# A change to a kernel

A Trainium2 kernel in Tile for eight cores. Each change is traced through the code before it is run; then its result is given, and at the end why.

## The reference

~~~python
import numpy as np
import jax
import jax.numpy as jnp
def _softmax(x, axis=-1):
    return jax.nn.softmax(x, axis=axis)
def _gelu(x):
    return jax.nn.gelu(x, approximate=True)
def _silu(x):
    return jax.nn.silu(x)
def _sigmoid(x):
    return jax.nn.sigmoid(x)
def _layernorm(x, axis=-1, eps=1e-05):
    m = jnp.mean(x, axis=axis, keepdims=True)
    v = jnp.var(x, axis=axis, keepdims=True)
    return (x - m) / jnp.sqrt(v + eps)
def _scatter_add(tgt, idx, src, axis=0):
    return tgt.at[idx].add(src)
def _segment_sum(src, seg, n):
    return jax.ops.segment_sum(src, seg, n)
kernel_name = 'mk_cond_seq_d1_seqx_r4_6c8ee7'
def setup_float32(seed: int=0):
    np.random.seed(seed)
    _w = jnp.asarray
    def _rec_inputs():
        import jax
        import jax.numpy as jnp
        _rk = jax.random.key(0)
        x = 1.648e-05 + 1 * jax.random.normal(jax.random.fold_in(_rk, 1), (32, 256, 288), jnp.float32)
        _lenS = 256 - jax.random.randint(jax.random.fold_in(_rk, 7), (32,), 0, max(1, 256 // 4) + 1, jnp.int32)
        _lenS2 = 256 - jax.random.randint(jax.random.fold_in(_rk, 8), (32,), 0, max(1, 256 // 4) + 1, jnp.int32)
        cond_1152 = 0.00914911 + 1.00357 * jax.random.normal(jax.random.fold_in(_rk, 11), (32, 288), jnp.float32)
        return (x, cond_1152)
    x, cond_1152 = _rec_inputs()
    def _L0_cond_setup():
        import jax, jax.numpy as jnp
        import numpy as np
        B, L, C = (8, 256, 288)
        H = 16
        D = C // H
        FF = int(C * 4.0)
        EPS = 1e-06
        def _layernorm(x):
            mu = jnp.mean(x, axis=-1, keepdims=True)
            var = jnp.mean(jnp.square(x - mu), axis=-1, keepdims=True)
            return (x - mu) * jax.lax.rsqrt(var + EPS)
        def _modulate(x, shift, scale):
            return x * (1.0 + scale) + shift
        def _attention(h, W_qkv, b_qkv, W_proj, b_proj):
            b, l, c = h.shape
            qkv = h @ W_qkv + b_qkv
            qkv = qkv.reshape(b, l, 3, H, D)
            q, k, v = (qkv[:, :, 0], qkv[:, :, 1], qkv[:, :, 2])
            scale = D ** (-0.5)
            scores = jnp.einsum('blhd,bmhd->bhlm', q * scale, k)
            attn = jax.nn.softmax(scores, axis=-1)
            o = jnp.einsum('bhlm,bmhd->blhd', attn, v).reshape(b, l, c)
            return o @ W_proj + b_proj
        key = jax.random.key(0)
        ks = jax.random.split(key, 12)
        s = 0.02
        return {'x': jax.random.normal(ks[0], (B, L, C), jnp.float32), 'c': jax.random.normal(ks[1], (B, 1, C), jnp.float32), 'W_qkv': jax.random.normal(ks[2], (C, 3 * C), jnp.float32) * s, 'b_qkv': jnp.zeros((3 * C,), jnp.float32), 'W_proj': jax.random.normal(ks[3], (C, C), jnp.float32) * s, 'b_proj': jnp.zeros((C,), jnp.float32), 'W_fc1': jax.random.normal(ks[4], (C, FF), jnp.float32) * s, 'b_fc1': jnp.zeros((FF,), jnp.float32), 'W_fc2': jax.random.normal(ks[5], (FF, C), jnp.float32) * s, 'b_fc2': jnp.zeros((C,), jnp.float32), 'W_ada': jax.random.normal(ks[6], (C, 6 * C), jnp.float32) * s, 'b_ada': jnp.zeros((6 * C,), jnp.float32)}
    _L0_cond_all = _L0_cond_setup()
    _L0_cond_in = {k: v for k, v in _L0_cond_all.items() if k in ('W_qkv', 'b_qkv', 'W_proj', 'b_proj', 'W_fc1', 'b_fc1', 'W_fc2', 'b_fc2', 'W_ada', 'b_ada')}
    del _L0_cond_all
    return {'x': x, 'cond_1152': cond_1152, 'L0_cond_W_qkv': _L0_cond_in['W_qkv'], 'L0_cond_b_qkv': _L0_cond_in['b_qkv'], 'L0_cond_W_proj': _L0_cond_in['W_proj'], 'L0_cond_b_proj': _L0_cond_in['b_proj'], 'L0_cond_W_fc1': _L0_cond_in['W_fc1'], 'L0_cond_b_fc1': _L0_cond_in['b_fc1'], 'L0_cond_W_fc2': _L0_cond_in['W_fc2'], 'L0_cond_b_fc2': _L0_cond_in['b_fc2'], 'L0_cond_W_ada': _L0_cond_in['W_ada'], 'L0_cond_b_ada': _L0_cond_in['b_ada']}
def reference_float32(x, cond_1152, L0_cond_W_qkv, L0_cond_b_qkv, L0_cond_W_proj, L0_cond_b_proj, L0_cond_W_fc1, L0_cond_b_fc1, L0_cond_W_fc2, L0_cond_b_fc2, L0_cond_W_ada, L0_cond_b_ada):
    import jax
    import jax.numpy as jnp
    def _L0_cond_ref(x, c, W_qkv, b_qkv, W_proj, b_proj, W_fc1, b_fc1, W_fc2, b_fc2, W_ada, b_ada):
        import jax, jax.numpy as jnp
        import numpy as np
        B, L, C = (8, 256, 288)
        H = 16
        D = C // H
        FF = int(C * 4.0)
        EPS = 1e-06
        def _layernorm(x):
            mu = jnp.mean(x, axis=-1, keepdims=True)
            var = jnp.mean(jnp.square(x - mu), axis=-1, keepdims=True)
            return (x - mu) * jax.lax.rsqrt(var + EPS)
        def _modulate(x, shift, scale):
            return x * (1.0 + scale) + shift
        def _attention(h, W_qkv, b_qkv, W_proj, b_proj):
            b, l, c = h.shape
            qkv = h @ W_qkv + b_qkv
            qkv = qkv.reshape(b, l, 3, H, D)
            q, k, v = (qkv[:, :, 0], qkv[:, :, 1], qkv[:, :, 2])
            scale = D ** (-0.5)
            scores = jnp.einsum('blhd,bmhd->bhlm', q * scale, k)
            attn = jax.nn.softmax(scores, axis=-1)
            o = jnp.einsum('bhlm,bmhd->blhd', attn, v).reshape(b, l, c)
            return o @ W_proj + b_proj
        ada = jax.nn.silu(c) @ W_ada + b_ada
        shift_msa, scale_msa, gate_msa, shift_mlp, scale_mlp, gate_mlp = jnp.split(ada, 6, axis=-1)
        h = _modulate(_layernorm(x), shift_msa, scale_msa)
        x = x + gate_msa * _attention(h, W_qkv, b_qkv, W_proj, b_proj)
        h = _modulate(_layernorm(x), shift_mlp, scale_mlp)
        mlp = jax.nn.gelu(h @ W_fc1 + b_fc1, approximate=True) @ W_fc2 + b_fc2
        x = x + gate_mlp * mlp
        return x
    x = _L0_cond_ref(x, cond_1152[:, None, :], L0_cond_W_qkv, L0_cond_b_qkv, L0_cond_W_proj, L0_cond_b_proj, L0_cond_W_fc1, L0_cond_b_fc1, L0_cond_W_fc2, L0_cond_b_fc2, L0_cond_W_ada, L0_cond_b_ada)
    return x
_drawn_inputs = setup_float32
def setup_float32(seed=0):
    import zlib
    import numpy as np
    out = dict(_drawn_inputs(seed))
    spreads = {'L0_cond_b_qkv': (0.0, 0.8),
     'L0_cond_b_proj': (0.0, 0.36),
     'L0_cond_b_fc1': (0.0, 0.8),
     'L0_cond_b_fc2': (0.0, 0.362),
     'L0_cond_b_ada': (0.0, 0.397)}
    factors = {'L0_cond_W_qkv': 8.0, 'L0_cond_W_proj': 5.523}
    for name, (base, spread) in spreads.items():
        noise = np.random.default_rng([zlib.crc32(name.encode()), seed]).standard_normal(out[name].shape)
        drawn = base * np.exp(spread * noise) if base else spread * noise
        out[name] = jnp.asarray(drawn.astype(out[name].dtype))
    for name, factor in factors.items():
        out[name] = (out[name] * factor).astype(out[name].dtype)
    return out
def setup_inputs():
    return {k: jnp.asarray(v).astype(jnp.bfloat16) for k, v in setup_float32(0).items()}
def reference(**inputs):
    out = reference_float32(**{k: v.astype(jnp.float32) for k, v in inputs.items()})
    return jax.tree.map(lambda v: v.astype(jnp.bfloat16), out)
~~~

## The kernel

This version passes the check below.

~~~python
from concourse import mybir
import concourse.bass as bass
from concourse.libnrt import ArmIdentity
from concourse.kernels.custom_comms.operand import get_peer_info
ET = mybir.EngineType
AF = mybir.ActivationFunctionType
ALU = mybir.AluOpType
BF = mybir.dt.bfloat16
F32 = mybir.dt.float32
NB = 4
C = 288
H = 16
D = 18
FF = 1152
NC_ARMS = 128
SHIFT = 40.0
RC_LO, RC_HI = 1e-30, 1e25
PIECES = [(0, 0, 2), (1, 0, 2), (2, 0, 2), (3, 0, 1), (3, 1, 2)]
def input_shard_spec():
    sh = ("core_a", "core_b", "hbm")
    return {"x": (sh, None, None), "cond_1152": (sh, None)}
def kernel(tc, ins, outs):
    nc = tc.nc
    x, cond = ins["x"], ins["cond_1152"]
    wqkv_d, bqkv_d = ins["L0_cond_W_qkv"], ins["L0_cond_b_qkv"]
    wproj_d, bproj_d = ins["L0_cond_W_proj"], ins["L0_cond_b_proj"]
    wfc1_d, bfc1_d = ins["L0_cond_W_fc1"], ins["L0_cond_b_fc1"]
    wfc2_d, bfc2_d = ins["L0_cond_W_fc2"], ins["L0_cond_b_fc2"]
    wada_d, bada_d = ins["L0_cond_W_ada"], ins["L0_cond_b_ada"]
    out = outs[0]
    by_logical = {a.logical: a for a in (ArmIdentity(k, n=NC_ARMS) for k in range(NC_ARMS))}
    PSUM = bass.MemoryType.PSUM
    with (
        tc.tile_pool(name="const", bufs=1) as cp,
        tc.tile_pool(name="work", bufs=2) as wp,
        tc.tile_pool(name="small", bufs=4) as sp,
        tc.tile_pool(name="dram", bufs=1, space=bass.MemoryType.DRAM) as dp,
        tc.tile_pool(name="sps", bufs=3, space=PSUM) as sps,
        tc.tile_pool(name="wps", bufs=2, space=PSUM) as wps,
    ):
        cin = cp.tile([4, C], BF, name="cin")
        xt = [cp.tile([128, 2, C], BF, name=f"xt{b}") for b in range(NB)]
        wada = cp.tile([97, 3, 6 * C], BF, name="wada")
        wqkv = cp.tile([128, 3, 3 * C], BF, name="wqkv")
        wpad = cp.tile([128, 3, 2, H, 32], BF, name="wpad")
        wproj = cp.tile([97, 3, C], BF, name="wproj")
        wfc1 = cp.tile([128, 3, FF], BF, name="wfc1")
        wfc2 = cp.tile([128, 9, C], BF, name="wfc2")
        qkb = cp.tile([128, 4, 2, 1], BF, name="qkb")
        bvb = cp.tile([128, C], BF, name="bvb")
        bf1b = cp.tile([128, 9], BF, name="bf1b")
        bf1 = cp.tile([128, 9], F32, name="bf1")
        bf2 = cp.tile([128, C], BF, name="bf2")
        warm = cp.tile([128, 512], BF, name="warm")
        ident = cp.tile([128, 128], BF, name="ident")
        mhalf = cp.tile([128, 2, 1], F32, name="mhalf")
        csT = cp.tile([97, 3, 4], BF, name="csT")
        adaT = cp.tile([128, 4, 3, 4], F32, name="adaT")
        grow = cp.tile([4, 2, C], BF, name="grow")
        gdram = dp.tile([4, 2, C], BF, name="gdram")
        gbc = cp.tile([128, NB, 2, C], BF, name="gbc")
        wpj = cp.tile([97, NB, 3, C], BF, name="wpj")
        hT = [cp.tile([128, 3, 256], BF, name=f"hT{b}") for b in range(NB)]
        h2T = [cp.tile([128, 3, 512], BF, name=f"h2T{p}") for p in range(2)]
        oT = [cp.tile([97, 3, 256], BF, name=f"oT{b}") for b in range(NB)]
        vt = [cp.tile([128, 2, H, D + 1], BF, name=f"vt{b}") for b in range(NB)]
        x2 = [cp.tile([128, 2, C], BF, name=f"x2{b}") for b in range(NB)]
        mine = [cp.tile([128, 2, C], BF, name=f"mine{b}") for b in range(NB)]
        rcall = cp.tile([128, NB, 2, H, 1], F32, name="rcall")
        ones = cp.tile([128, 1], F32, name="ones")
        every = [cp.tile([128, 7, j1 - j0, C], BF, name=f"every{b}_{j0}") for b, j0, j1 in PIECES]
        q0, q1 = nc.sync, nc.scalar
        def rows(w, p):
            return w.rearrange("(k p) n -> p k n", p=p)
        def load_split(dst, w):
            q0.dma_start(out=dst[:, 0:2, :], in_=rows(w[0:256, :], 128))
            for i in range(4):
                q0.dma_start(out=dst[32 * i:32 * i + 32, 2, :], in_=w[256:288, :])
        q1.dma_start(out=xt[0][:], in_=x[0].rearrange("(p j) c -> p j c", j=2))
        q0.dma_start(out=cin[:], in_=cond[:, :])
        q0.dma_start(out=wada[0:96, :, 0:2 * C], in_=rows(wada_d, 96)[:, :, 0:2 * C])
        q0.dma_start(out=wada[96:97, 2, :], in_=bada_d[None, :])
        load_split(wqkv, wqkv_d)
        nc.vector.memset(qkb[:], 0.0)
        for h in range(4):
            for s in range(2):
                q1.dma_start(out=qkb[32 * h:32 * h + D, :, s, 0],
                             in_=bqkv_d[s * C:(s + 1) * C].rearrange("(g h d) -> h d g", g=4, h=4)[h])
        for b in range(1, NB):
            q0.dma_start(out=xt[b][:], in_=x[b].rearrange("(p j) c -> p j c", j=2))
        q0.dma_start(out=bvb[:], in_=bqkv_d[2 * C:3 * C].partition_broadcast(128))
        q0.dma_start(out=wada[0:96, :, 2 * C:6 * C], in_=rows(wada_d, 96)[:, :, 2 * C:6 * C])
        q0.dma_start(out=wproj[0:96, :, :], in_=rows(wproj_d, 96))
        q0.dma_start(out=wproj[96:97, 2, :], in_=bproj_d[None, :])
        load_split(wfc1, wfc1_d)
        q0.dma_start(out=bf1b[:], in_=bfc1_d.rearrange("(f p) -> p f", p=128))
        q0.dma_start(out=wfc2[:], in_=rows(wfc2_d, 128))
        q0.dma_start(out=bf2[:], in_=bfc2_d[:].partition_broadcast(128))
        nc.vector.memset(warm[:], 0.0)
        nc.vector.memset(mhalf[:], -0.5)
        nc.vector.memset(ones[:], 1.0)
        nc.vector.memset(csT[96:97, 2, :], 1.0)
        nc.gpsimd.memset(ident[:], 0.0)
        nc.gpsimd.affine_select(
            out=ident[:], in_=ident[:], pattern=[[-1, 128]], compare_op=ALU.not_equal,
            fill=1.0, base=0, channel_multiplier=1,
        )
        def kk(k):
            return 97 if k == 2 else 96
        with (
            tc.collective(replica_groups=[list(range(8))], shared_outs=[e[:] for e in every], sems=len(PIECES)) as cc,
            tc.manual_schedule(engines={ET.PE, ET.Activation, ET.DVE, ET.Pool}),
        ):
            def warmup(n):
                ps = sps.tile([128, 2, 512], F32, name="ss")
                for _ in range(n):
                    nc.tensor.matmul(ps[:, 0], warm[:, 0:128], warm[:], start=True, stop=True)
            def cond_prep():
                th = sp.tile([4, C], F32, name="th")
                nc.scalar.activation(th[:], cin[:], AF.Tanh, scale=0.5)
                nc.vector.tensor_scalar(th[:], th[:], 1.0, 0.5, op0=ALU.add, op1=ALU.mult)
                cs = sp.tile([4, C], BF, name="cs")
                nc.vector.tensor_tensor(cs[:], th[:], cin[:], op=ALU.mult)
                ctp = wps.tile([96, 3, 4], BF, name="wk")
                for k in range(3):
                    nc.tensor.transpose(ctp[:, k, :], cs[:, k * 96:(k + 1) * 96], ident[0:4, 0:4])
                nc.vector.tensor_copy(csT[0:96, :, :], ctp[:])
            def ada_vec(slot, v):
                aps = wps.tile([128, 3, 4], F32, name="wk")
                spans = [(0, 128, 0, 0), (0, 128, 1, 128)] + [(32 * i, 32, 2, 256) for i in range(4)]
                for p0, m, ck, col in spans:
                    for k in range(3):
                        nc.tensor.matmul(
                            aps[p0:p0 + m, ck, :], wada[0:kk(k), k, v * C + col:v * C + col + m],
                            csT[0:kk(k), k, :], start=k == 0, stop=k == 2)
                nc.vector.tensor_scalar(adaT[:, slot], aps[:], 1.0 if slot % 2 else 0.0, None, op0=ALU.add)
            def gates():
                for gi, v in ((0, 2), (1, 5)):
                    ps = wps.tile([4, C], F32, name="wk")
                    for k in range(3):
                        nc.tensor.matmul(ps[:], csT[0:kk(k), k, :], wada[0:kk(k), k, v * C:(v + 1) * C],
                                         start=k == 0, stop=k == 2)
                    nc.vector.tensor_copy(grow[:, gi, :], ps[:])
                nc.sync.dma_start(out=gdram[:], in_=grow[:])
                nc.sync.dma_start(out=gbc[:].rearrange("p b g c -> p (b g c)"),
                                  in_=gdram[:].rearrange("b g c -> (b g c)").partition_broadcast(128))
            def fold_proj(b):
                for k in range(3):
                    nc.gpsimd.tensor_tensor(wpj[0:kk(k), b, k, :], wproj[0:kk(k), k, :],
                                            gbc[0:kk(k), b, 0, :], op=ALU.mult)
            def ln_stats(src, on_dve):
                xn = wp.tile([128, 2, 384], BF, name="xn", bufs=3)
                mv = sp.tile([128, 2, 2], F32, name="mv")
                rs = sp.tile([128, 2, 1], F32, name="rs")
                nm = sp.tile([128, 2, 1], F32, name="nm")
                for j in range(2):
                    st = sp.tile([128, 6], F32, name="st")
                    nc.vector.bn_stats(st[:], src[:, j, :])
                    nc.vector.bn_aggr(mv[:, j], st[:])
                nc.gpsimd.tensor_scalar(rs[:], mv[:, :, 1:2], 1e-6, None, op0=ALU.add)
                nc.gpsimd.tensor_tensor(rs[:], rs[:], mhalf[:], op=ALU.pow)
                if not on_dve:
                    nc.gpsimd.tensor_tensor(nm[:], mv[:, :, 0:1], rs[:], op=ALU.mult)
                    nc.gpsimd.tensor_scalar(nm[:], nm[:], -1.0, None, op0=ALU.mult)
                for j in range(2):
                    for o, i in ((xn[:, j, 0:256], src[:, j, 0:256]),
                                 (xn[:, j, 256:384].rearrange("p (r c) -> p r c", r=4),
                                  src[:, j, None, 256:288].to_broadcast([128, 4, 32]))):
                        if on_dve:
                            nc.vector.tensor_scalar(o, i, mv[:, j, 0:1], rs[:, j], op0=ALU.subtract, op1=ALU.mult)
                        else:
                            nc.gpsimd.tensor_scalar(o, i, rs[:, j], nm[:, j], op0=ALU.mult, op1=ALU.add)
                return xn
            def ln_transpose(xn, dst, b, s_sh, s_sc, ev):
                tp = wps.tile([128, 3, 256], BF, name="wk")
                for k in range(3):
                    for j in range(2):
                        nc.tensor.transpose(tp[:, k, j * 128:(j + 1) * 128], xn[:, j, k * 128:(k + 1) * 128], ident[:])
                for k in range(3):
                    if ev[k] == "a":
                        nc.scalar.activation(dst[:, k], tp[:, k, :], AF.Identity,
                                             bias=adaT[:, s_sh, k, b:b + 1], scale=adaT[:, s_sc, k, b:b + 1])
                    else:
                        nc.vector.tensor_scalar(dst[:, k], tp[:, k, :], adaT[:, s_sc, k, b:b + 1],
                                                adaT[:, s_sh, k, b:b + 1], op0=ALU.mult, op1=ALU.add)
            def h2view(b):
                return h2T[b // 2][:, :, (b % 2) * 256:(b % 2) * 256 + 256]
            def pad_weights():
                for k in range(3):
                    for s in range(2):
                        w = wqkv[:, k, s * C:s * C + 32]
                        win = bass.AP(w.tensor, w.offset, [list(w.ap[0]), [D, H], [1, 32]])
                        nc.vector.tensor_copy(wpad[:, k, s], win)
            def wcols(s, g):
                return slice(4 * g, 4 * g + 4)
            def qk_pair(b, g0, qk):
                pss = [wps.tile([128, 2, 256], F32, name="wk") for _ in range(2)]
                for s in range(2):
                    for i in range(2):
                        g = g0 + i
                        r = 32 * g
                        nc.tensor.matmul(
                            pss[i][:, s, :], wpad[r:r + 32, 2, s, 4 * g:4 * g + 4].rearrange("p h d -> p (h d)"),
                            hT[b][r:r + 32, 2, :], start=True, stop=False)
                    for i in range(2):
                        g = g0 + i
                        for k in range(2):
                            nc.tensor.matmul(
                                pss[i][:, s, :], wpad[:, k, s, 4 * g:4 * g + 4].rearrange("p h d -> p (h d)"),
                                hT[b][:, k, :], start=False, stop=k == 1)
                for i in range(2):
                    g = g0 + i
                    nc.vector.tensor_tensor(qk[:, g], pss[i][:], qkb[:, g].to_broadcast([128, 2, 256]), op=ALU.add)
            def v_proj(b):
                pss = [wps.tile([128, C], F32, name="wk") for _ in range(2)]
                for j in range(2):
                    r = 32 * j
                    nc.tensor.matmul(pss[j][:], hT[b][r:r + 32, 2, j * 128:(j + 1) * 128],
                                     wqkv[r:r + 32, 2, 2 * C:3 * C], start=True, stop=False)
                for j in range(2):
                    for k in range(2):
                        nc.tensor.matmul(pss[j][:], hT[b][:, k, j * 128:(j + 1) * 128],
                                         wqkv[:, k, 2 * C:3 * C], start=False, stop=k == 1)
                    nc.vector.tensor_tensor(
                        vt[b][:, j, :, 0:D], pss[j][:].rearrange("p (h d) -> p h d", h=H),
                        bvb[:].rearrange("p (h d) -> p h d", h=H), op=ALU.add)
            def score_group(qk, pt, g):
                sss = [sps.tile([128, 2, 2, 256], F32, name="ss") for _ in range(2)]
                for kt in range(2):
                    for i in range(4):
                        r = 32 * i
                        nc.tensor.matmul(
                            sss[i // 2][:, i % 2, kt, :], qk[r:r + D, g, 1, kt * 128:(kt + 1) * 128],
                            qk[r:r + D, g, 0, :], start=True, stop=True)
                for i in range(2):
                    h0 = 4 * g + 2 * i
                    nc.scalar.activation(pt[:, h0:h0 + 2], sss[i][:], AF.Exp, bias=-SHIFT, scale=D ** -0.5)
            def pv(b, j, pt, osb):
                ops = wps.tile([128, H, D + 1], F32, name="wk")
                for h in range(H):
                    for kt in range(2):
                        nc.tensor.matmul(
                            ops[:, h, :], pt[:, h, kt, j * 128:(j + 1) * 128], vt[b][:, kt, h, :],
                            start=kt == 0, stop=kt == 1)
                rc = rcall[:, b, j]
                nc.vector.reciprocal(rc, ops[:, :, D:D + 1])
                nc.vector.tensor_tensor(
                    osb[:, j, :].rearrange("p (h d) -> p h d", h=H), ops[:, :, 0:D],
                    rc.to_broadcast([128, H, D]), op=ALU.mult)
            def o_transpose(b, osb):
                tp = wps.tile([96, 3, 256], BF, name="wk")
                for k in range(3):
                    for j in range(2):
                        nc.tensor.transpose(tp[:, k, j * 128:(j + 1) * 128], osb[:, j, k * 96:(k + 1) * 96], ident[:])
                nc.vector.tensor_copy(oT[b][0:96, :, :], tp[:])
            def proj(b):
                for j in range(2):
                    ps = wps.tile([128, C], F32, name="wk")
                    for k in range(3):
                        nc.tensor.matmul(
                            ps[:], oT[b][0:kk(k), k, j * 128:(j + 1) * 128],
                            wpj[0:kk(k), b, k, :], start=k == 0, stop=k == 2)
                    nc.vector.tensor_tensor(x2[b][:, j, :], ps[:], xt[b][:, j, :], op=ALU.add)
            def unsafe_count():
                lim = sp.tile([128, NB * 2 * H], F32, name="lim")
                cnt = sp.tile([128, 1], F32, name="cnt")
                rcf = rcall[:].rearrange("p b j h o -> p (b j h o)")
                nc.vector.tensor_scalar(lim[:], rcf, RC_LO, RC_HI, op0=ALU.max, op1=ALU.min)
                nc.vector.scalar_tensor_tensor(lim[:], lim[:], 1.0, rcf, op0=ALU.mult, op1=ALU.not_equal,
                                               accum_out=cnt[:])
                ps = wps.tile([1, 1], F32, name="wk")
                nc.tensor.matmul(ps[:], cnt[:], ones[:], start=True, stop=True)
                flag = sp.tile([1, 1], mybir.dt.int32, name="flag")
                nc.vector.tensor_copy(flag[:], ps[:])
                return nc.values_load(flag[0:1, 0:1], min_val=0, max_val=NB * 2 * H * 128,
                                      skip_runtime_bounds_check_because="a count of tile elements")
            def exact_batch(b):
                qk = wp.tile([128, 4, 2, 256], BF, name="qk")
                qk_pair(b, 0, qk)
                qk_pair(b, 2, qk)
                pt = wp.tile([128, H, 2, 256], BF, name="pt")
                for h in range(H):
                    r, g = 32 * (h % 4), h // 4
                    for j in range(2):
                        ps = wps.tile([128, 256], F32, name="wk")
                        nc.tensor.matmul(ps[:], qk[r:r + D, g, 0, j * 128:(j + 1) * 128], qk[r:r + D, g, 1, :],
                                         start=True, stop=True)
                        mx = sp.tile([128, 1], F32, name="mx")
                        nc.vector.tensor_reduce(mx[:], ps[:], axis=mybir.AxisListType.X, op=ALU.max)
                        nc.vector.tensor_scalar(mx[:], mx[:], -(D ** -0.5), None, op0=ALU.mult)
                        pr = wp.tile([128, 256], BF, name="pr")
                        nc.scalar.activation(pr[:], ps[:], AF.Exp, bias=mx[:], scale=D ** -0.5)
                        tp = wps.tile([128, 2, 128], BF, name="wk")
                        for kt in range(2):
                            nc.tensor.transpose(tp[:, kt, :], pr[:, kt * 128:(kt + 1) * 128], ident[:])
                        nc.vector.tensor_copy(pt[:, h, :, j * 128:(j + 1) * 128], tp[:])
                ob = wp.tile([128, 2, C], BF, name="osb")
                pv(b, 0, pt, ob)
                pv(b, 1, pt, ob)
                o_transpose(b, ob)
                proj(b)
                ln_transpose(ln_stats(x2[b], True), h2view(b), b, 2, 3, "ddd")
            def fc1_quad(p, f0, n, gl):
                pss = [sps.tile([128, 2, 512], F32, name="ss") for _ in range((n + 1) // 2)]
                for f in range(f0, f0 + n):
                    i = f - f0
                    for k in range(2):
                        nc.tensor.matmul(pss[i // 2][:, i % 2], wfc1[:, k, f * 128:(f + 1) * 128], h2T[p][:, k, :],
                                         start=k == 0, stop=False)
                for f in range(f0, f0 + n):
                    i = f - f0
                    r = 32 * i
                    nc.tensor.matmul(pss[i // 2][:, i % 2], wfc1[r:r + 32, 2, f * 128:(f + 1) * 128],
                                     h2T[p][r:r + 32, 2, :], start=False, stop=True)
                for f in range(f0, f0 + n):
                    i = f - f0
                    nc.scalar.activation(gl[:, f, :], pss[i // 2][:, i % 2], AF.Gelu_apprx_tanh, bias=bf1[:, f:f + 1])
            def fc2_tile(b, j, gl):
                t0 = (b % 2) * 256 + j * 128
                ps = wps.tile([128, C], F32, name="wk")
                for f in range(9):
                    nc.tensor.matmul(ps[:], gl[:, f, t0:t0 + 128], wfc2[:, f, :], start=f == 0, stop=f == 8)
                tmp = wp.tile([128, C], BF, name="tmp")
                nc.vector.tensor_tensor(tmp[:], ps[:], bf2[:], op=ALU.add)
                tm2 = wp.tile([128, C], BF, name="tm2")
                nc.vector.tensor_tensor(tm2[:], tmp[:], gbc[:, b, 1, :], op=ALU.mult)
                nc.vector.tensor_tensor(mine[b][:, j, :], tm2[:], x2[b][:, j, :], op=ALU.add)
            def exchange(i):
                b, j0, j1 = PIECES[i]
                orows = out.rearrange("(r b) (p j) c -> b p r j c", b=NB, j=2)[b][:, :, j0:j1]
                mv_ = mine[b][:, j0:j1]
                for arm in tc.SwitchCoreId([ET.Pool, ET.SP], n=NC_ARMS):
                    rank = arm.logical % 8
                    base = arm.logical - rank
                    if rank:
                        info = get_peer_info(arm.pa, by_logical[base].pa)
                        cc.remote_dma(
                            every[i][:, rank - 1], mv_,
                            remote_sem=cc.sems[i], pid=info.peer_pid, routing_id=info.peer_routing_id,
                            dma_engine_mask=info.peer_dma_mask)
                    else:
                        total = sum(
                            bin(get_peer_info(by_logical[base + r].pa, arm.pa).peer_dma_mask).count("1")
                            for r in range(1, 8))
                        nc.sync.dma_start(out=orows[:, 0], in_=mv_)
                        if i == 0:
                            cc.wait_entry_barrier(synchronizes=[e[:] for e in every])
                        cc.wait_inc(cc.sems[i], total, acquire=[every[i][:]])
                        nc.sync.dma_start(out=orows[:, 1:8], in_=every[i][:])
            warmup(8)
            xns = [None] * NB
            xns[0] = ln_stats(xt[0], True)
            cond_prep()
            ada_vec(1, 1)
            ada_vec(0, 0)
            ln_transpose(xns[0], hT[0], 0, 0, 1, "ada")
            for b in range(NB):
                nc.gpsimd.memset(vt[b][:, :, :, D:D + 1], 1.0)
            pad_weights()
            qks = [wp.tile([128, 4, 2, 256], BF, name="qk")]
            qk_pair(0, 0, qks[0])
            xns[1] = ln_stats(xt[1], False)
            pts, osb = [], None
            for b in range(NB):
                pt = wp.tile([128, H, 2, 256], BF, name="pt")
                pts.append(pt)
                qk = qks[b]
                if b + 1 < NB:
                    qks.append(wp.tile([128, 4, 2, 256], BF, name="qk"))
                for g in range(4):
                    score_group(qk, pt, g)
                    if g == 0:
                        if b == 0:
                            qk_pair(0, 2, qk)
                            ln_transpose(xns[1], hT[1], 1, 0, 1, "ddd")
                        v_proj(b)
                        if b:
                            osb = wp.tile([128, 2, C], BF, name="osb")
                            pv(b - 1, 0, pts[b - 1], osb)
                            if b + 2 < NB:
                                xns[b + 2] = ln_stats(xt[b + 2], False)
                        else:
                            xns[2] = ln_stats(xt[2], False)
                    elif g == 1:
                        if b:
                            pv(b - 1, 1, pts[b - 1], osb)
                            if b + 2 < NB:
                                ln_transpose(xns[b + 2], hT[b + 2], b + 2, 0, 1, "ddd")
                            if b == 3:
                                xns[0] = ln_stats(x2[0], False)
                                xns[1] = ln_stats(x2[1], False)
                        else:
                            gates()
                            ada_vec(3, 4)
                            ada_vec(2, 3)
                            nc.gpsimd.memset(oT[0][96:97, 2, :], 1.0)
                            nc.gpsimd.memset(oT[1][96:97, 2, :], 1.0)
                            nc.gpsimd.memset(oT[2][96:97, 2, :], 1.0)
                            nc.gpsimd.memset(oT[3][96:97, 2, :], 1.0)
                            nc.vector.tensor_copy(bf1[:], bf1b[:])
                    elif g == 2:
                        if b + 1 < NB:
                            qk_pair(b + 1, 0, qks[b + 1])
                        if b:
                            o_transpose(b - 1, osb)
                        else:
                            ln_transpose(xns[2], hT[2], 2, 0, 1, "ddd")
                            fold_proj(0)
                            fold_proj(1)
                        if b == 3:
                            ln_transpose(xns[0], h2view(0), 0, 2, 3, "ddd")
                    elif g == 3:
                        if b:
                            proj(b - 1)
                        if b + 1 < NB:
                            qk_pair(b + 1, 2, qks[b + 1])
                        if b == 1:
                            fold_proj(2)
                            fold_proj(3)
                        if b == 3:
                            ln_transpose(xns[1], h2view(1), 1, 2, 3, "ddd")
            gls = [wp.tile([128, 9, 512], BF, name="gl") for _ in range(2)]
            osb = wp.tile([128, 2, C], BF, name="osb")
            xns[2] = ln_stats(x2[2], False)
            fc1_quad(0, 0, 4, gls[0])
            pv(3, 0, pts[3], osb)
            pv(3, 1, pts[3], osb)
            fc1_quad(0, 4, 4, gls[0])
            o_transpose(3, osb)
            ln_transpose(xns[2], h2view(2), 2, 2, 3, "ddd")
            fc1_quad(0, 8, 1, gls[0])
            proj(3)
            xns[3] = ln_stats(x2[3], True)
            ln_transpose(xns[3], h2view(3), 3, 2, 3, "ddd")
            with tc.If(unsafe_count() > 0):
                for b in range(NB):
                    exact_batch(b)
                fc1_quad(0, 0, 4, gls[0])
                fc1_quad(0, 4, 4, gls[0])
                fc1_quad(0, 8, 1, gls[0])
            for b in range(2):
                for j in range(2):
                    fc2_tile(b, j, gls[0])
                exchange(b)
            fc1_quad(1, 0, 4, gls[1])
            fc1_quad(1, 4, 4, gls[1])
            fc1_quad(1, 8, 1, gls[1])
            fc2_tile(2, 0, gls[1])
            fc2_tile(2, 1, gls[1])
            exchange(2)
            fc2_tile(3, 0, gls[1])
            exchange(3)
            fc2_tile(3, 1, gls[1])
            exchange(4)
~~~

## The check

Each version is built for the chip and then run in the instruction-level simulator with its race detector on. The run must end, and the outputs must be finite and agree with the reference within bounds. A version can fail by a data race, a semaphore race, a deadlock, NaN or inf, wrong values, a read of memory that it has not written, or a refusal by the build. The simulator fills memory that was never written with NaN and refuses most reads of bytes that still belong to an earlier tile. Tile gives a tile its slot at its first write; tiles of one tag take their slots in the order in which the code first writes them, while other ready work may be reordered; a deadlock over slots is found when the kernel is built. The race detector takes semaphore waits and drains, with what follows from them, as order. Queue order serves between TensorE's matmuls and transposes, except in the row-tile case below; on another engine it does not order a compute instruction's write after an earlier compute instruction's read, whatever the distance. It also counts as data races, when nothing orders them, two engines on one PSUM bank and 32-partition quadrant, reads included; two matmuls from different row tiles of one tiling mode into one bank and quadrant; and two Pool instructions in which different Q7 cores both read or both write the same 16 partitions, the cores being counted from each operand's start partition. A wait on an engine's compute instruction covers its earlier compute instructions. Most reads of SBUF or PSUM bytes last written under another tensor's name are refused, padding included.

## Change 1, to the kernel above

~~~diff
--- before.py
+++ after.py
@@ -13,7 +13,7 @@
 D = 18
 FF = 1152
 NC_ARMS = 128
-SHIFT = 40.0
+SHIFT = 400.0
 RC_LO, RC_HI = 1e-30, 1e25
 PIECES = [(0, 0, 2), (1, 0, 2), (2, 0, 2), (3, 0, 1), (3, 1, 2)]
 def input_shard_spec():
~~~

### Trace

1. The diff has one hunk. `SHIFT = 40.0` becomes `SHIFT = 400.0`. Its one use is `AF.Exp, bias=-SHIFT, scale=D ** -0.5` in `score_group`, which writes `pt`. No tile, tag, shape, bank, semaphore or index changes.

2. Size of the scores. `W_qkv` has spread 0.02 × 8 = 0.16. A modulated row of 288 entries has rms near 1.2, so q and k have spread near 0.16 × 17 × 1.2 ≈ 3.3. A scaled score over D = 18 then has spread near 11, and the largest of 256 keys is some tens. With bias -40 the row sum stays in fp32 range. With -400, exp of about -360 lies far below the smallest fp32 value, near exp(-103). The Trainium skill says exp is about 0 far negative. So nearly all of `pt` is 0.

3. Consequence in `pv`. The column at `D` of `vt` is 1.0, so `ops[:, :, D:D + 1]` is 0 and `nc.vector.reciprocal` gives inf in `rcall`. The following multiply is 0 × inf, so `osb` is NaN. `o_transpose`, `proj`, `x2`, `h2T` and `gls[0]` carry it. Does that reach an output? `unsafe_count` stands before every `fc2_tile`, so that must be run by hand.

4. `unsafe_count`. For rc = inf, max with 1e-30 leaves inf and min with 1e25 gives 1e25. `ALU.not_equal` against `rcf` gives 1. One partition holds 4 × 2 × 16 = 128 entries, so `cnt` is at most 128, and the matmul with `ones` sums at most 128 × 128 = 16384. `max_val=NB * 2 * H * 128` is 16384, so the load stays in bounds. `rcall` holds inf, not NaN, so the count is finite and positive, and `tc.If(unsafe_count() > 0)` is taken.

5. Does the branch rewrite every poisoned buffer? For b = 0, `exact_batch` recomputes `qk` from `hT[0]`, which the softmax never touched. It writes all of a new `pt`: h = 0..15, both kt through `pt[:, h, :, j * 128:(j + 1) * 128]`, j = 0 and 1. `pv` rewrites `rcall[:, b, j]` and both halves of `ob`. `o_transpose` rewrites `oT[b][0:96]`; row 96 keeps its ones. `proj` rewrites `x2[b]` from `xt[b]` and `wpj`, both clean. `ln_transpose` rewrites `h2view(b)`. Batches 1, 2 and 3 do the same, covering both `h2T` tiles.

6. `gls[0]` held NaN from the first `fc1_quad(0, ...)` calls. The branch calls them again over f = 0..3, 4..7 and 8, each writing 512 columns, so all nine slices are replaced. `gls[1]` is first written after the branch, from the repaired `h2T[1]`. `fc2_tile` reads `x2`, `gl` and `gbc`; none is left poisoned.

7. Values of the exact path. `mx` becomes -max × scale and is the Exp bias, so each row's largest term is 1 and the sum lies between 1 and 256. The transpose turns [query, key] into [key, query], the layout `pv` reads. No shift remains.

8. Is the newly executed code ordered? `ps` and `tp` alternate on tag `wk` with two slots, one bank each. DVE reads `ps` in `tensor_reduce`, then ACT reads the same bank; ACT needs `mx`, which DVE writes afterwards, so these two never overlap. Successive heads use different row tiles, but a `ps` slot is reused only after its readers release it. The build already contained this branch, so slot allocation is unchanged. Waits are generated for the branch from tile accesses.

9. Could non-finite intermediates themselves count? The stated condition is that outputs be finite. Inf in `rcall` and NaN in `osb` are real passing values, so a simulator that rejects any non-finite intermediate would stop at the first `pv`. The printed code does not decide that.

10. Weighing. No ordering, space or operand changes. The fault suspected is NaN from a zero row sum; `tc.If(unsafe_count() > 0)` and the full rewrite inside it close it for the outputs. The riskiest access is the read of `gls[0]` in `fc2_tile(0, 0, gls[0])`, closed by the three `fc1_quad(0, ...)` calls in the branch. The forecast is a pass, with intermediate NaN as the main alternative.

Verdict before the run: it passes the check (chance of passing: 60 in 100).

### Result

The version produced NaN or inf.

~~~text
concourse.bass_interp.WorkerFailure: Worker process crashed during simulation: 1 (exit code 1), 2 (exit code 1), 3 (exit code 1), 4 (exit code 1), 5 (exit code 1), 6 (exit code 1), 7 (exit code 1), 8 (exit code 1)
Worker 1 raised bass_rust.NonfiniteError: rcall_158 has 36864 nonfinite elements, 100%
(The other workers' errors are in this exception's `raised`, and on stderr.)
~~~

## Trying a fix

Step 3 found the inf in `rcall`, and step 9 the possible refusal. The message's 36864 is 128 × 16 × 18, the `rc.to_broadcast([128, H, D])` read in `pv`. A repair can keep the reciprocal finite yet above `RC_HI`; flooring the sum at 1e-30 does both.

~~~diff
--- before.py
+++ after.py
@@ -244,5 +244,6 @@
                             start=kt == 0, stop=kt == 1)
                 rc = rcall[:, b, j]
-                nc.vector.reciprocal(rc, ops[:, :, D:D + 1])
+                nc.vector.tensor_scalar(rc, ops[:, :, D:D + 1], 1e-30, None, op0=ALU.max)
+                nc.vector.reciprocal(rc, rc)
                 nc.vector.tensor_tensor(
                     osb[:, j, :].rearrange("p (h d) -> p h d", h=H), ops[:, :, 0:D],
~~~

A zero sum now gives a reciprocal near 1e30, and 0 × 1e30 is 0, so `osb` stays finite. 1e30 exceeds `RC_HI` = 1e25, so `unsafe_count` still flags it and the branch rewrites `x2`, `h2T` and `gls[0]`. No tile or bank is added. The main risk is that `exact_batch` may now be executed for the first time, and a race or wrong value there would show only now; its slots and waits look sound. Chance of passing: 82 in 100.

The patched version passed the check.

The run confirms that flooring the sum before `nc.vector.reciprocal` is enough in the simulator; the patched version was not run on a chip. It keeps `SHIFT = 400.0`, but it only quiets the check: a zero row sum is still a zero row sum, its reciprocal is now near 1e30 instead of inf, `unsafe_count` flags it either way, and the branch recomputes the same buffers. Whether `exact_batch` ran is not printed, but values that agree, with nearly all of `pt` zero, imply it. The result of the first attention pass is still discarded, which is the doing of `SHIFT = 400.0` and which the patch does not undo; each `pv` gains one DVE instruction.

## Why change 1 failed

The deciding rule comes from the message and the stated failure class: a nonfinite float value that a VectorE instruction reads on the way fails the run, even if it would be rewritten later. `unsafe_count` comes after every `pv` of the main path, so it is never reached. Before the change, `bias=-SHIFT` with 40 kept the row sums in fp32 range, and their reciprocals finite.

On a chip only the checker objects: the inf is counted, and the branch recomputes `rcall`, `oT`'s data rows, `x2`, `h2T` and `gls[0]` before any output reads them (not run).

The trace in hindsight. Step 9 went wrong. It rightly saw that a simulator that rejects non-finite intermediates "would stop at the first `pv`", but it took "that outputs be finite" as the stated condition and called the inf and NaN "real passing values". The listed failures include plain "NaN or inf", without limiting it to the outputs. The riskiest access in step 10 was therefore the read of `rc` in `pv`, not the read of `gls[0]`, and the fallback did not close it.

Step 3's "Does that reach an output?" moved the question to the wrong place. Steps 4 to 7 are sound about recovery: the bound 128 × 128 = 16384 is right, and the branch rewrites all four batches. They concern code that the failing run never reached; the pass of the patched version agrees with them. The trace named no second fault, and no run showed one.

To carry over. When a constant in a softmax shift changes, work out the smallest row sum and its reciprocal in fp32 at the first use. A fallback that later rewrites the poisoned tiles does not save a run whose checker refuses nonfinite operands on the way.
